# A change to a kernel

A Trainium2 kernel in raw Bass. Each change is traced through the code before it is run; then its result is given, and at the end why.

## The inputs

From the reference program:

~~~python
kernel_name = 'mk_metaformer_d2_conv_nchw2048_r4_3d731f'
~~~

The reference program's inputs, by name, type and shape:

~~~text
x: float32 [16, 512, 24, 12]
L0_conv_pe_W: float32 [512, 192]
L0_conv_pe_b: float32 [192]
L0_conv_ln_g: float32 [192]
L0_conv_ln_b: float32 [192]
L0_conv_in_W: float32 [192, 768]
L0_conv_conv_w: float32 [384, 1, 3]
L0_conv_conv_b: float32 [384]
L0_conv_xproj_W: float32 [384, 80]
L0_conv_dt_W: float32 [48, 384]
L0_conv_dt_b: float32 [384]
L0_conv_A_log: float32 [384, 16]
L0_conv_D_param: float32 [384]
L0_conv_out_W: float32 [384, 512]
L0_ffn_gate_up_proj: float32 [4, 512, 1024]
L0_ffn_down_proj: float32 [4, 512, 512]
L1_conv_pe_W: float32 [512, 192]
L1_conv_pe_b: float32 [192]
L1_conv_ln_g: float32 [192]
L1_conv_ln_b: float32 [192]
L1_conv_in_W: float32 [192, 768]
L1_conv_conv_w: float32 [384, 1, 3]
L1_conv_conv_b: float32 [384]
L1_conv_xproj_W: float32 [384, 80]
L1_conv_dt_W: float32 [48, 384]
L1_conv_dt_b: float32 [384]
L1_conv_A_log: float32 [384, 16]
L1_conv_D_param: float32 [384]
L1_conv_out_W: float32 [384, 512]
L1_ffn_router_gate: float32 [8, 512]
L1_ffn_expert_gate_up: float32 [8, 512, 512]
L1_ffn_expert_down: float32 [8, 256, 512]
~~~

## The kernel

This version passes the check below. Parts that the changes do not touch are left out, as marked.

~~~python
from contextlib import ExitStack
import concourse.bass as bass
import numpy as np
from concourse import mybir
P = 128
B, CH, H, W = 16, 512, 24, 12
S = H * W
T = B * S
KC = CH // P
HID, INNER, NS, RANK = 192, 384, 16, 48
HH = HID // 2
JC = INNER // P
L = 9
NT = B * L
TT = NT // 2
IB = B // 2
ROWT = S // 3
NROW = T // ROWT
XG = 8
GR = 6
NG = NROW // GR
XR = 3 * GR
TILES = T // P
E0, I0 = 4, 512
E1, I1 = 8, 256
CN = 288
NC = T // E0 // CN
EJ = TILES // E0
PIECE = 1024
PE0 = KC * (2 * I0 + CH) // PIECE
PE1 = (KC * 2 * I1 + 2 * CH) // PIECE
NP0, NP1 = E0 * PE0, E1 * PE1
MT = 2 * TILES + E1
ZT = 4
XSR = 4
GRING = 4
TB = (6, 7, 0)
def metaformer(nc, x, c_mat, c_ind, c_up, c_rout, pe_W, vec_hid, in_W, vec_inner, a_log, xproj, dt_W, out_W,
               w_ffn, router, out):
    f32, f32r, i32 = mybir.dt.float32, mybir.dt.float32r, mybir.dt.int32
    ALU, ACT, AX = mybir.AluOpType, mybir.ActivationFunctionType, mybir.AxisListType
    ds = bass.ds
    bc_dram = nc.dram_tensor("bc_dram", (2, 2 * NS, NT), f32, kind="Internal").ap()
    stat_dram = nc.dram_tensor("stat_dram", (2, E0, EJ * P), f32, kind="Internal").ap()
    xs_dram = nc.dram_tensor("xs_dram", (MT * P, CH), f32, kind="Internal").ap()
    y_dram = nc.dram_tensor("y_dram", (MT * P, CH), f32, kind="Internal").ap()
    ctx = ExitStack()
    with ctx:
        def sb(name, shape, dt=f32, life=ctx):
            return life.enter_context(nc.sbuf_tensor("sb_" + name, shape, dt))
        def sem(name):
            return ctx.enter_context(nc.semaphore(name))
        X = sb("X", [P, KC, T])
        mats = sb("mats", [P, 3, P])
        ident, ones, triu = mats[:, 0, :], mats[:, 1, :], mats[:, 2, :]
        eps = sb("eps", [P, 2])
        zero = sb("zero", [P, P])
        raw = sb("raw", [P, 2, PIECE])
        MV = sb("MV", [P, NROW, 2])
        ST6 = sb("ST6", [P, 2, GR, 6])
        SD = sb("SD", [P, NROW])
        RS = sb("RS", [P, NROW])
        PS = ctx.enter_context(nc.psum_tensor("ps", [P, 8, 512], f32))
        mix = ExitStack()
        before = nc.sbuf_bytes_remaining
        score = sb("score", [P, 2, TILES], f32, mix)
        pos = sb("pos", [P, 2, TILES], i32, mix)
        tile_expert = sb("tile_expert", [P, MT], i32, mix)
        tile_end = sb("tile_end", [P, E1], i32, mix)
        kept = before - nc.sbuf_bytes_remaining
        tables = ExitStack()
        R = {n: sb("R_" + n, [P, TILES, E1], f32, tables)
             for n in ("log", "e", "p", "oh1", "oh2", "t", "O", "pe")}
        q36 = {n: sb("q_" + n, [P, TILES], f32, tables) for n in ("mx", "sm", "rs", "m1", "m2", "k", "den", "pf")}
        scT = {n: sb("s_" + n, [P, E1, TILES], f32, tables) for n in ("tot", "inc", "exc", "cmp")}
        tables_end = nc.sbuf_bytes_remaining
        tables.close()
        gH = sb("gH", [TT, 2, CH], f32r, mix)
        gL = sb("gL", [TT, 2, CH], f32r, mix)
        upM = sb("upM", [TT, IB, S], f32r, mix)
        assert nc.sbuf_bytes_remaining <= tables_end
        MR = sb("MR", [P, 2 * TILES], f32, mix)
        statT = sb("statT", [2 * TILES, P], f32, mix)
        rw = sb("rw", [P, KC, E1], f32, mix)
        wbar = sb("wbar", [P, E1], f32, mix)
        body = ExitStack()
        mterm = sb("mterm", [P, NT], f32, body)
        pT = sb("pT", [P, KC, NT], f32, body)
        peW = sb("peW", [P, KC, HID], f32, body)
        vhid = sb("vhid", [TT, 3, HID], f32, body)
        inW = sb("inW", [HH, 2, 2 * INNER], f32, body)
        vinn = sb("vinn", [P, JC, 6], f32, body)
        alog = sb("alog", [P, JC, NS], f32, body)
        xpW = sb("xpW", [P, JC, RANK + 2 * NS], f32, body)
        dtW = sb("dtW", [RANK, INNER], f32, body)
        outW = sb("outW", [P, JC, CH], f32, body)
        tk = sb("tk", [TT, 2, HID], f32, body)
        mvh = sb("mvh", [TT, 2, 2], f32, body)
        sth = sb("sth", [TT, 2, 6], f32, body)
# ... lines 100 to 116 left out
        RI = sb("RI", [ROWT, NROW, 3], f32, patch)
        RM = sb("RM", [ROWT, NROW, 3], f32, patch)
        upS = sb("upS", [TT, IB, S], f32, patch)
        patch.close()
        scan_at = nc.sbuf_bytes_remaining
        db = sb("db", [P, 2, NS, NT], f32, body)
        hs = sb("hs", [P, NS, NT], f32, body)
        Bb = sb("Bb", [P, 2 * NS, NT], f32, body)
        a1 = sb("a1", [P, 2, NS, NT], f32, body)
        body.close()
        moe_in = ExitStack()
        XN = sb("XN", [P, TILES, CH], f32, moe_in)
        rout = sb("rout", [P, E1 + TILES + MT + E1 * TILES], f32, moe_in)
        e8 = {n: sb("e_" + n, [P, E1], f32, moe_in) for n in ("nt", "end", "base")}
        tcmp = sb("tcmp", [P, MT, E1 - 1], f32, moe_in)
        texp = sb("texp", [P, MT], f32, moe_in)
        nmr = sb("nmr", [P, TILES], f32, moe_in)
        moe_in_end = nc.sbuf_bytes_remaining
        moe_in.close()
        mix.close()
        ffn0 = ExitStack()
        w0 = [None, sb("w0_1", [P, 2, PE0 * PIECE], f32r, ffn0)]
        rmb = sb("rmb", [P, 2, CN], f32, ffn0)
        xr = sb("xr", [P, KC, CN], f32, ffn0)
        sg = sb("sg", [P, 2, CN], f32, ffn0)
        sb("pad0", [P, (nc.sbuf_bytes_remaining - scan_at) // 4], f32, ffn0)
        w0[0] = sb("w0_0", [P, 2, PE0 * PIECE], f32r, ffn0)
        xnH = sb("xnH", [P, KC, CN], f32r, ffn0)
        xnL = sb("xnL", [P, KC, CN], f32r, ffn0)
        itH = sb("itH", [P, KC, CN], f32r, ffn0)
        itL = sb("itL", [P, KC, CN], f32r, ffn0)
        ffn0.close()
        ffn1 = ExitStack()
# ... lines 150 to 174 left out
        x_loaded = [sem(f"x_loaded_{g}") for g in range(XG)]
        mixw, upm = sem("mix_weights"), sem("up_matrix")
        tp_ready, xtok_ready = sem("tp_ready"), sem("xtok_ready")
        st_done, mv_done, sd_ready = sem("st_done"), sem("mv_done"), sem("sd_ready")
# ... lines 179 to 187 left out
        a1_zero, scanned = sem("a1_zero"), sem("scanned")
        y_ready, og_ready, gh_ready, g_ready = sem("y_ready"), sem("og_ready"), sem("gh_ready"), sem("g_ready")
        up_ready, up_added = sem("up_ready"), sem("up_added")
        lt_ready, lt_free, lst_done, lmv_done = sem("lt_ready"), sem("lt_free"), sem("lst_done"), sem("lmv_done")
        lsd_ready, mr_ready = sem("lsd_ready"), sem("mr_ready")
        mrT, statT_ready, stats_out = sem("mrT"), sem("statT_ready"), sem("stats_out")
        dve = sem("dve_step")
        raw_loaded, split_step = [sem(f"raw_loaded_{r}") for r in range(2)], sem("split_step")
        w0_ready = sem("w0_ready")
        rm_loaded, rm_free, xr_done = sem("rm_loaded"), sem("rm_free"), sem("xr_done")
        xn_ready = sem("xn_ready")
        gu_ready, gu_free, sg_ready, sg_free = sem("gu_ready"), sem("gu_free"), sem("sg_ready"), sem("sg_free")
        it_step, it_ready = sem("it_step"), sem("it_ready")
        dn_ready, dn_free = sem("dn_ready"), sem("dn_free")
        wb_ready, wb_sb, rw_ready = sem("wb_ready"), sem("wb_sb"), sem("rw_ready")
        logit_ready, r_e, r_O, r_pre, r_tot = (sem("logit_ready"), sem("router_exp"), sem("router_onehot"),
                                               sem("router_prefix"), sem("router_totals"))
        routed, rexp_in, xnorm, nmr_ready = sem("routed"), sem("rexp_in"), sem("xnorm"), sem("nmr_ready")
        scattered = sem("scattered")
        w1_ready, slot_free = sem("w1_ready"), sem("slot_free")
        xs_loaded = [sem(f"xs_loaded_{r}") for r in range(XSR)]
        t_ready, xt_hi, xt_ready = sem("t_ready"), sem("xt_hi"), sem("xt_ready")
        g_up, sgt_ready, h_ready = sem("g_up"), sem("sgt_ready"), sem("h_ready")
        th_ready, ht_hi, ht_ready = sem("th_ready"), sem("ht_hi"), sem("ht_ready")
        d_ready, y_out, y_stored = sem("d_ready"), sem("y_out"), [sem("y_stored_0"), sem("y_stored_1")]
        g_loaded = [sem(f"g_loaded_{r}") for r in range(GRING)]
        gs_ready, gt_ready = sem("gs_ready"), sem("gt_ready")
        f_ready, f_added, stored = sem("f_ready"), sem("f_added"), sem("stored")
        def behind(engine, signal, i):
            if not isinstance(i, int) or i >= 2:
                engine.wait_ge(signal, i - 1)
        def images_before(tokens):
            return -(-tokens // S)
        block = ctx.enter_context(nc.Block())
        @block.sync
        def _(sp):
            sp.dma_start(mats[:, :, :], c_mat).then_inc(consts, 16)
            def load_mix_weights(l):
                for dst, src in ((ind[:, :], c_ind), (peW[:, :, :], pe_W[l]), (inW[:, :, :], in_W[l]),
                                 (vinn[:, :, :], vec_inner[l]), (alog[:, :, :], a_log[l]),
                                 (xpW[:, :, :], xproj[l]), (dtW[:, :], dt_W[l]), (outW[:, :, :], out_W[l])):
                    sp.dma_start(dst, src).then_inc(mixw, 16)
                sp.dma_start(vhid[:, :, :], vec_hid[l:l + 1].broadcast_to((TT, 3, HID))).then_inc(mixw, 16)
                sp.dma_start(upS[:, :, :], c_up).then_inc(mixw, 16)
            def exchange(l):
                sp.wait_ge(bc_ready, l + 1)
                sp.dma_start(bc_dram[l], bc[:, :]).then_inc(bc_out, 16)
                sp.wait_ge(bc_out, l * 16 + 16)
                sp.wait_ge(p_ready, l * 2 + 2)
                sp.dma_start(Bb[:, :, :], bc_dram[l:l + 1].broadcast_to((P, 2 * NS, NT))).then_inc(bc_in, 16)
            for b in range(B):
                if b == 2:
# ... lines 240 to 244 left out
            zrow = xs_dram.rearrange("(m p z) c -> m p (z c)", z=ZT, p=P)
            with sp.Fori(0, MT // ZT) as m:
                sp.dma_start(zrow[ds(m, 1)].rearrange("m p (a c) -> p (m a) c", c=P),
                             zero[:, :].unsqueeze(1).broadcast_to((P, ZT * CH // P, P))).then_inc(filled, 16)
            sp.wait_ge(statT_ready, 1)
            sp.dma_start(stat_dram.rearrange("a e (j t) -> (a e j) t", t=P), statT[:, :]).then_inc(stats_out, 16)
            sp.wait_ge(stats_out, 16)
            with sp.Fori(0, E0) as e:
                for c in range(NC):
                    sp.wait_ge(rm_free, e * NC + c + 1)
                    sp.dma_start(rmb[:, :, :],
                                 stat_dram[:, ds(e, 1), c * CN:(c + 1) * CN].rearrange("a e n -> e a n")
                                 .broadcast_to((P, 2, CN))).then_inc(rm_loaded, 16)
            sp.wait_ge(dn_free, E0 * NC + 1)
            load_mix_weights(1)
            sp.dma_start(rw[:, :, :], router).then_inc(upm, 16)
            exchange(1)
            sp.wait_ge(up_added, 2 * B + 2 * B)
            sp.wait_ge(g_ready, 2 + 2)
            sp.dma_start(rout[:, :], c_rout).then_inc(upm, 16)
            sp.wait_ge(scattered, 16 * 2 * TILES)
            xs_t = xs_dram.rearrange("(m p) c -> m p c", p=P)
            y_t = y_dram.rearrange("(m p) c -> m p c", p=P)
            def load(i, r):
                if not isinstance(i, int):
                    sp.wait_ge(t_ready, i - (XSR - 1))
                sp.dma_start(xs[:, r:r + 1, :], xs_t[i:i + 1].rearrange("m p c -> p m c") if isinstance(i, int)
                             else xs_t[ds(i, 1)].rearrange("m p c -> p m c")).then_inc(xs_loaded[r], 16)
            def store(i, r):
                sp.wait_ge(y_out, i + 1)
                sp.dma_start(y_t[ds(i, 1)].rearrange("m p c -> p m c"), ysb[:, r:r + 1, :]).then_inc(y_stored[r], 16)
            for i in range(XSR):
                load(i, i)
# ... lines 278 to 289 left out
        def _(pool):
            def split(p, dst_h, dst_l):
                r = p % 2
                pool.wait_ge(raw_loaded[r], 16 * (p // 2 + 1))
                pool.tensor_copy(dst_h, raw[:, r, :]).then_inc(split_step, 1)
                pool.wait_ge(split_step, 2 * p + 1)
                pool.tensor_tensor(dst_l, raw[:, r, :], dst_h.bitcast(f32), ALU.subtract).then_inc(split_step, 1)
                pool.wait_ge(split_step, 2 * p + 2)
                if p + 2 < NP0 + NP1:
                    pool.dma_start(raw[:, r, :], w_ffn[p + 2]).then_inc(raw_loaded[r], 16)
            def scan_inputs(l):
                pool.wait_ge(du_ready, l + 1)
                pool.wait_ge(bc_in, l * 16 + 16)
                for j in range(JC):
                    if j >= 2:
                        pool.wait_ge(scanned, l * JC + j - 1)
                    pool.tensor_tensor(db[:, j % 2, :, :], du[:, j:j + 1, :].broadcast_to((P, NS, NT)),
                                       Bb[:, 0:NS, :], ALU.mult).then_inc(db_ready, 1)
            pool.dma_start(raw[:, 0, :], w_ffn[0]).then_inc(raw_loaded[0], 16)
            pool.dma_start(raw[:, 1, :], w_ffn[1]).then_inc(raw_loaded[1], 16)
            scan_inputs(0)
            pool.wait_ge(y_ready, 1)
            for e in range(E0):
                if e == 1:
# ... lines 314 to 321 left out
            def split_expert(e):
                for q in range(PE1):
                    split(NP0 + e * PE1 + q, *(w1[:, 1 - e % 2, a, 2 * q:2 * q + 2, :].rearrange("p k n -> p (k n)")
                                               for a in range(2)))
                pool.sem_inc(w1_ready, 1)
            pool.wait_ge(y_ready, 2)
            split_expert(0)
            pool.wait_ge(routed, 2)
            pool.wait_ge(filled, 16 * (MT // ZT))
            for t in range(TILES):
                pool.wait_ge(xnorm, t + 1)
                for k in range(2):
                    pool.indirect_dma_start(
                        xs_dram, bass.IndirectOffsetOnAxis(ap=pos[:, k, t:t + 1], axis=0), XN[:, t, :], None)\
                        .then_inc(scattered, 16)
            pool.wait_ge(scattered, 16 * 2 * TILES)
# ... lines 338 to 353 left out
        def _(pe):
            def pool_patches(l, g):
                pe.wait_ge(ri_ready, l * 2 * NG + 2 * (g + 1))
                for t in range(g * GR, (g + 1) * GR):
                    for k in range(KC):
                        pe.matmul(PS[:, 4 + k // 2, (k % 2) * NT + 3 * t:(k % 2) * NT + 3 * t + 3],
                                  xtok[:, t % XR, k * P:(k + 1) * P], RI[:, t, :], start=True, stop=True)
                pe.matmul(PS[:, 3, 3 * g * GR:3 * (g + 1) * GR], ones[0:ROWT, :],
                          RM[:, g * GR:(g + 1) * GR, :].rearrange("p t a -> p (t a)"), start=True, stop=True)\
                    .then_inc(pooled, 1)
# ... lines 364 to 381 left out
            def mixer(l):
                pe.wait_ge(mixw, l * 160 + 160)
                pe.wait_ge(p_ready, l * 2 + 2)
                for tt in range(2):
                    for k in range(KC):
                        last = pe.matmul(PS[0:TT, tt, 0:HID], pT[:, k, tt * TT:(tt + 1) * TT], peW[:, k, :],
                                         start=k == 0, stop=k == KC - 1)
                last.then_inc(tok_ready, 1)
                pe.wait_ge(tk_ready, l + 1)
                for tt in range(2):
                    for h in range(2):
                        last = pe.transpose(PS[0:HH, 2, h * NT + tt * TT:h * NT + (tt + 1) * TT],
                                            tk[:, tt, h * HH:(h + 1) * HH], ident[0:TT, 0:TT])
                last.then_inc(tkT, 1)
                pe.wait_ge(tT_ready, l + 1)
                pe.wait_ge(mterm_ready, l + 1)
                pe.wait_ge(p_ready, l * 2 + 2)
                for m in range(2 * JC):
                    for h in range(2):
                        last = pe.matmul(PS[:, 3 + m // JC, (m % JC) * NT:(m % JC + 1) * NT],
                                         inW[:, h, m * P:(m + 1) * P], tT[:, h, :], start=h == 0, stop=h == 1)
                    if m % JC == JC - 1:
                        last.then_inc(xz_ready, 1)
                pe.wait_ge(u_ready, l + 1)
                for j in range(JC):
                    last = pe.matmul(PS[0:2 * NS, 5, 0:NT], xpW[:, j, RANK:], uu[:, j, :],
                                     start=j == 0, stop=j == JC - 1)
                last.then_inc(dbc_ready, 1)
                for j in range(JC):
                    last = pe.matmul(PS[0:RANK, 6, 0:NT], xpW[:, j, 0:RANK], uu[:, j, :],
                                     start=j == 0, stop=j == JC - 1)
                last.then_inc(dbc_ready, 1)
                pe.wait_ge(dl_ready, l + 1)
                for j in range(JC):
                    last = pe.matmul(PS[:, 7, j * NT:(j + 1) * NT], dtW[:, j * P:(j + 1) * P], dl[:, :],
                                     start=True, stop=True)
                last.then_inc(dt_ready, 1)
                for j in range(JC):
                    pe.wait_ge(hc_ready, l * JC + j + 1)
                    for n in range(NS):
                        last = pe.matmul(PS[:, 2, j * NT:(j + 1) * NT], ident, a1[:, j % 2, n, :],
                                         start=n == 0, stop=n == NS - 1)
                    last.then_inc(ysum, 1)
                pe.wait_ge(y_ready, l + 1)
                for tt in range(2):
                    for j in range(JC):
                        last = pe.matmul(PS[0:TT, tt, :], yy[:, j, tt * TT:(tt + 1) * TT], outW[:, j, :],
                                         start=j == 0, stop=j == JC - 1)
                last.then_inc(og_ready, 1)
            def upsample(l, b):
                for half in range(2):
                    if b:
                        pe.wait_ge(up_added, l * 2 * B + 2 * (b - 1) + half + 1)
                    for k in (2 * half, 2 * half + 1):
                        for g, first in ((gH, True), (gL, False)):
                            last = pe.matmul(PS[:, 2 + k, 0:S], g[:, b // IB, k * P:(k + 1) * P],
                                             upM[:, b % IB, :], start=first, stop=not first)
                    last.then_inc(up_ready, 1)
            def tile_transposes(l, q, view):
                if q >= len(TB):
                    pe.wait_ge(lt_free, l * TILES + q - len(TB) + 1)
                for k in range(KC):
                    last = pe.transpose(PS[:, TB[q % len(TB)], k * P:(k + 1) * P], view(k), ident)
                last.then_inc(lt_ready, 1)
            pe.wait_ge(consts, 16)
            patches(0)
# ... lines 448 to 450 left out
            for b in range(B):
                upsample(0, b)
                while q < TILES and images_before(E0 * P * (q // E0 + 1)) <= b:
                    pe.wait_ge(up_added, 2 * images_before(E0 * P * (q // E0 + 1)))
                    tile_transposes(0, q, lambda k: Xe[:, k, q % E0, (q // E0) * P:(q // E0 + 1) * P])
                    q += 1
            while q < TILES:
                pe.wait_ge(up_added, 2 * images_before(E0 * P * (q // E0 + 1)))
                tile_transposes(0, q, lambda k: Xe[:, k, q % E0, (q // E0) * P:(q // E0 + 1) * P])
                q += 1
            pe.wait_ge(mr_ready, 2)
            pe.transpose(PS[0:2 * TILES, 2, 0:P], MR[:, :], ident).then_inc(mrT, 1)
            def three(out_ap, wl, wh, xl, xh, start, stop):
                pe.matmul(out_ap, wh, xh, start=start, stop=False)
                pe.matmul(out_ap, wl, xh, start=False, stop=False)
                return pe.matmul(out_ap, wh, xl, start=False, stop=stop)
            pe.wait_ge(statT_ready, 1)
            with pe.Fori(0, E0 // 2) as ee:
# ... lines 469 to 487 left out
                                last = three(PS[:, 4 + h, 0:CN], w0[s][:, 1, o:o + P], w0[s][:, 0, o:o + P],
                                             itL[:, k, :], itH[:, k, :], k == 0, k == KC - 1)
                        last.then_inc(dn_ready, 1)
            patches(1)
            mixer(1)
            pe.wait_ge(upm, 16)
            pe.wait_ge(gh_ready, 1 + 1)
            pe.wait_ge(g_ready, 2 + 2)
            for k in range(KC):
                last = pe.matmul(PS[:, 1, 0:E1], ones, rw[:, k, :], start=k == 0, stop=k == KC - 1)
            last.then_inc(wb_ready, 1)
            pe.wait_ge(rw_ready, 1)
            pe.wait_ge(g_ready, 2 + 2)
            def router_tile(t):
                pe.wait_ge(up_added, 2 * B + 2 * images_before(P * (t + 1)))
                tile_transposes(1, t, lambda k: X[:, k, t * P:(t + 1) * P])
                for k in range(KC):
                    last = pe.matmul(PS[:, 1, t * E1:(t + 1) * E1], X[:, k, t * P:(t + 1) * P], rw[:, k, :],
                                     start=k == 0, stop=k == KC - 1)
                return last
            t = 0
            for b in range(B):
                upsample(1, b)
                while t < TILES and images_before(P * (t + 1)) <= b:
                    router_tile(t)
                    t += 1
            while t < TILES:
                last = router_tile(t)
                t += 1
            last.then_inc(logit_ready, 1)
            pe.wait_ge(r_O, 1)
            O = R["O"][:, :, :].rearrange("p t e -> p (t e)")
            pe.matmul(PS[:, 2, 0:TILES * E1], triu, O, start=True, stop=True).then_inc(r_pre, 1)
            pe.matmul(PS[:, 3, 0:TILES * E1], ones, O, start=True, stop=True).then_inc(r_pre, 1)
            pe.wait_ge(routed, 2)
            def transposes(i, turn, r, s):
                pe.wait_ge(xs_loaded[r], 16 * turn + 16)
                behind(pe, xt_ready, i)
                for k in range(KC):
                    last = pe.transpose(PS[:, s, k * P:(k + 1) * P], xs[:, r, k * P:(k + 1) * P], ident)
                last.then_inc(t_ready, 1)
            def slot_of(i):
                e = pe.value_load(tile_expert[0:1, i:i + 1] if isinstance(i, int) else tile_expert[0:1, ds(i, 1)],
                                  min_val=0, max_val=E1 - 1)
                return e, (e + 1) % 2
            def gate_up(i, s, slot, ks):
                for k in ks:
                    wh = w1[:, ds(slot, 1), 0, k, :]
                    wl = w1[:, ds(slot, 1), 1, k, :]
                    pe.matmul(PS[:, 2 + s, :], xtH[:, s, k, :], wh, start=k == 0, stop=False)
                    pe.matmul(PS[:, 2 + s, :], xtL[:, s, k, :], wh, start=False, stop=False)
                    last = pe.matmul(PS[:, 2 + s, :], xtH[:, s, k, :], wl, start=False, stop=k == KC - 1)
                return last
            def hidden_transposes(i, s):
                pe.wait_ge(h_ready, i + 1)
                behind(pe, ht_ready, i)
                for k in range(2):
                    last = pe.transpose(PS[:, 4 + s, k * P:(k + 1) * P], hh[:, s, k * P:(k + 1) * P], ident)
                last.then_inc(th_ready, 1)
            def down(i, s, slot):
                pe.wait_ge(ht_ready, i + 1)
                behind(pe, y_out, i)
                for k in range(2):
                    wh = w1[:, ds(slot, 1), 0, KC + k, :]
                    wl = w1[:, ds(slot, 1), 1, KC + k, :]
                    pe.matmul(PS[:, 6 + s, :], htH[:, s, k, :], wh, start=k == 0, stop=False)
                    pe.matmul(PS[:, 6 + s, :], htL[:, s, k, :], wh, start=False, stop=False)
                    last = pe.matmul(PS[:, 6 + s, :], htH[:, s, k, :], wl, start=False, stop=k == 1)
                last.then_inc(d_ready, 1)
# ... lines 557 to 570 left out
            transposes(0, 0, 0, 0)
            step(0, 0, 1, 0, first=True)
            for i in (1, 2, 3):
                step(i, i % 2, (i + 1) % XSR, (i + 1) // XSR)
# ... lines 575 to 581 left out
            for t in range(TILES):
# ... lines 583 to 585 left out
                for k in range(KC):
                    last = pe.transpose(PS[:, t % 4, k * P:(k + 1) * P], gt[:, t % 2, k * P:(k + 1) * P], ident)
                last.then_inc(f_ready, 1)
        @block.scalar
        def _(act):
            def patch_sd(l, g):
                act.wait_ge(mv_done, l * NROW + GR * (g + 1))
                act.activation(SD[0:ROWT, g * GR:(g + 1) * GR], MV[0:ROWT, g * GR:(g + 1) * GR, 1], ACT.Sqrt,
                               bias=eps[0:ROWT, 0:1]).then_inc(sd_ready, 1)
            def patches(l):
                for g in range(NG):
                    for t in range(g * GR, (g + 1) * GR):
                        act.wait_ge(tp_ready, l * NROW + t + 1)
                        if t >= XR and t % GR == 0:
                            act.wait_ge(pooled, l * NG + g - 2)
                        act.activation(xtok[:, t % XR, :], PS[0:ROWT, t % 3, :], ACT.Copy).then_inc(xtok_ready, 1)
                    if g:
                        patch_sd(l, g - 1)
                patch_sd(l, NG - 1)
                act.wait_ge(pooled, l * NG + NG)
                act.activation(mterm[:, :], PS[:, 3, 0:NT], ACT.Copy).then_inc(mterm_ready, 1)
            def mixer(l):
                act.wait_ge(var_h, l * 2 + 2)
                act.activation(sdh[:, :], mvh[:, :, 1], ACT.Sqrt, bias=eps[0:TT, 1:2]).then_inc(sd_h, 1)
                act.wait_ge(tkT, l + 1)
                act.activation(tT[:, :, :], PS[0:HH, 2, 0:2 * NT].rearrange("p (h t) -> p h t", h=2), ACT.Copy)\
                    .then_inc(tT_ready, 1)
                act.wait_ge(acc_ready, l + 1)
                act.activation(uu[:, :, :], acc[:, :, :], ACT.Silu).then_inc(u_ready, 1)
                act.wait_ge(xz_ready, l * 2 + 2)
                act.activation(sz[:, :, :], PS[:, 4, 0:JC * NT].rearrange("p (j t) -> p j t", j=JC), ACT.Silu)\
                    .then_inc(z_ready, 1)
                act.wait_ge(mixw, l * 160 + 160)
                act.activation(negA[:, :, :], alog[:, :, :], ACT.Exp).then_inc(ea_ready, 1)
                act.wait_ge(ab_ready, l + 1)
                act.activation(ab[:, :, :], ab[:, :, :], ACT.Exp, scale=-1.0).then_inc(ex_done, 1)
                act.wait_ge(ex_done, l * 2 + 1)
                act.activation(ab[:, :, :], ab[:, :, :], ACT.Ln, bias=1.0).then_inc(ex_done, 1)
                act.wait_ge(na_ready, l + 1)
                act.wait_ge(sp_ready, l + 1)
                act.wait_ge(a1_zero, l + 1)
                for j in range(JC):
                    if j >= 2:
                        act.wait_ge(ysum, l * JC + j - 1)
                    for n in range(NS):
                        last = act.activation(a1[:, j % 2, n, :].rearrange("p (b t) -> p b t", t=L)[:, :, 1:],
                                              delta[:, j, :].rearrange("p (b t) -> p b t", t=L)[:, :, 1:],
                                              ACT.Identity, scale=negA[:, j, n:n + 1], bias=1.0)
                    last.then_inc(a1_ready, 1)
                act.wait_ge(og_ready, l + 1)
                act.activation(gH[:, :, :], PS[0:TT, 0:2, :], ACT.Copy).then_inc(gh_ready, 1)
            patches(0)
            mixer(0)
            act.wait_ge(lmv_done, TILES)
            act.activation(SD[:, 0:TILES], MV[:, 0:TILES, 1], ACT.Sqrt, bias=eps[:, 1:2]).then_inc(lsd_ready, 1)
            act.wait_ge(mrT, 1)
            act.activation(statT[:, :], PS[0:2 * TILES, 2, 0:P], ACT.Copy).then_inc(statT_ready, 1)
            act.wait_ge(statT_ready, 1)
            act.wait_ge(stats_out, 16)
            with act.Fori(0, E0 * NC) as n:
                for m in range(KC):
                    act.wait_ge(gu_ready, n * KC + m + 1)
                    act.wait_ge(sg_free, n * KC + m + 1)
                    act.activation(sg[:, m % 2, :], PS[:, 2 * (m % 2), 0:CN], ACT.Silu).then_inc(sg_ready, 1)
            patches(1)
            mixer(1)
            act.wait_ge(wb_ready, 1)
            act.activation(wbar[:, :], PS[:, 1, 0:E1], ACT.Copy, scale=1.0 / CH).then_inc(wb_sb, 1)
            act.wait_ge(g_ready, 2 + 2)
            for t in range(TILES):
                act.wait_ge(lt_ready, TILES + t + 1)
                act.activation(XN[:, t, :], PS[:, TB[t % len(TB)], :], ACT.Copy).then_inc(lt_free, 1)
            act.wait_ge(lmv_done, TILES + TILES)
            act.activation(SD[:, 0:TILES], MV[:, 0:TILES, 1], ACT.Sqrt, bias=eps[:, 1:2]).then_inc(lsd_ready, 1)
            act.wait_ge(rexp_in, 1)
            act.activation(R["e"][:, :, :], R["t"][:, :, :], ACT.Exp).then_inc(r_e, 1)
            act.wait_ge(r_pre, 2)
            act.activation(scT["tot"][:, :, :], PS[:, 3, 0:TILES * E1].rearrange("p (t e) -> p e t", e=E1), ACT.Copy)\
                .then_inc(r_tot, 1)
            act.wait_ge(nmr_ready, 1)
            for t in range(TILES):
                act.activation(XN[:, t, :], XN[:, t, :], ACT.Identity, scale=RS[:, t:t + 1], bias=nmr[:, t:t + 1])\
                    .then_inc(xnorm, 1)
            def x_hi(i, s):
                act.wait_ge(t_ready, i + 1)
                behind(act, g_up, i)
                act.activation(xtH[:, s, :, :], PS[:, s, :].rearrange("p (k n) -> p k n", n=P), ACT.Copy)\
                    .then_inc(xt_hi, 1)
            def silu(i, s):
                act.wait_ge(g_up, i + 1)
                behind(act, h_ready, i)
                act.activation(sgt[:, s, :], PS[:, 2 + s, 0:512:2], ACT.Silu).then_inc(sgt_ready, 1)
            def h_hi(i, s):
                act.wait_ge(th_ready, i + 1)
                behind(act, d_ready, i)
                act.activation(htH[:, s, :, :], PS[:, 4 + s, 0:2 * P].rearrange("p (k n) -> p k n", n=P), ACT.Copy)\
                    .then_inc(ht_hi, 1)
            def y_copy(i, s, turn):
                act.wait_ge(d_ready, i + 1)
                if turn is not None:
                    act.wait_ge(y_stored[s], turn * 16)
                act.activation(ysb[:, s, :], PS[:, 6 + s, :], ACT.Copy).then_inc(y_out, 1)
            def step(i, s, turn, first=False, last=False):
                if not last:
                    x_hi(i + 1, 1 - s)
                if not first:
                    h_hi(i - 1, 1 - s)
                silu(i, s)
                if not first:
                    y_copy(i - 1, 1 - s, turn)
            act.wait_ge(scattered, 16 * 2 * TILES)
            x_hi(0, 0)
            step(0, 0, None, first=True)
            step(1, 1, None)
            step(2, 0, None)
# ... lines 701 to 704 left out
            step(MT - 2, 0, MT // 2 - 2)
            step(MT - 1, 1, MT // 2 - 1, last=True)
            h_hi(MT - 1, 1)
            y_copy(MT - 1, 1, MT // 2 - 1)
            for t in range(TILES):
                act.wait_ge(g_loaded[t % GRING], 32 * (t // GRING + 1))
                if t >= 2:
                    act.wait_ge(gt_ready, t - 1)
                act.activation(gs[:, t % 2, :], g1[:, t % GRING, :], ACT.Copy, scale=score[:, 0, t:t + 1])\
                    .then_inc(gs_ready, 1)
        @block.vector
        def _(v):
            steps = [0]
            def link(ins):
                steps[0] += 1
                ins.then_inc(dve, 1)
                v.wait_ge(dve, steps[0])
            def count(ins):
                steps[0] += 1
                return ins.then_inc(dve, 1)
            link(v.memset(zero[:, :], 0.0))
            link(v.memset(eps[:, 0:1], 1e-6))
            link(v.memset(eps[:, 1:2], 1e-5))
            def patch_weights(l, g):
                sl = slice(g * GR, (g + 1) * GR)
                v.wait_ge(mv_done, l * NROW + (g + 1) * GR)
                v.wait_ge(sd_ready, l * NG + g + 1)
                link(v.reciprocal(RS[0:ROWT, sl], SD[0:ROWT, sl]))
                ins = v.tensor_tensor(RI[:, sl, :], RS[0:ROWT, sl].unsqueeze(2).broadcast_to((ROWT, GR, 3)),
                                      ind[:, :].unsqueeze(1).broadcast_to((ROWT, GR, 3)), ALU.mult)
                ins.then_inc(ri_ready, 1)
                v.wait_ge(ri_ready, l * 2 * NG + 2 * g + 1)
                v.tensor_tensor(RM[:, sl, :], RI[:, sl, :],
                                MV[0:ROWT, sl, 0].unsqueeze(2).broadcast_to((ROWT, GR, 3)), ALU.mult)\
                    .then_inc(ri_ready, 1)
# ... lines 740 to 758 left out
            def mixer(l):
# ... lines 760 to 809 left out
                for j in range(JC):
# ... lines 811 to 817 left out
                    v.tensor_tensor_scan(flat(hs[:, :, :]), flat(a1[:, j % 2, :, :]), flat(db[:, j % 2, :, :]), 0.0,
                                         ALU.mult, ALU.add).then_inc(scanned, 1)
                    v.wait_ge(scanned, l * JC + j + 1)
                    v.tensor_tensor(a1[:, j % 2, :, :], hs[:, :, :], Bb[:, NS:, :], ALU.mult).then_inc(hc_ready, 1)
# ... lines 822 to 826 left out
                v.wait_ge(z_ready, l + 1)
                v.tensor_tensor(yy[:, :, :], yy[:, :, :], sz[:, :, :], ALU.mult).then_inc(y_ready, 1)
                v.wait_ge(gh_ready, l + 1)
                v.tensor_tensor(gL[:, :, :], PS[0:TT, 0:2, :], gH[:, :, :].bitcast(f32), ALU.subtract)\
                    .then_inc(g_ready, 1)
                v.wait_ge(g_ready, l * 2 + 2)
            def add_upsampled(l, b):
                for half in range(2):
                    v.wait_ge(up_ready, l * 2 * B + 2 * b + half + 1)
                    dst = X[:, 2 * half:2 * half + 2, b * S:(b + 1) * S]
                    v.tensor_tensor(dst, dst, PS[:, 2 + 2 * half:4 + 2 * half, 0:S], ALU.add).then_inc(up_added, 1)
            def token_stats(l, q, src, at, read):
                v.bn_stats(ST6[:, (q // GR) % 2, q % GR, :], src).then_inc(read, 1)
                if q % GR == GR - 1:
                    v.wait_ge(read, q + 1)
                    for i in range(q + 1 - GR, q + 1):
                        v.bn_aggr(MV[:, at(i), :], ST6[:, (i // GR) % 2, i % GR, :]).then_inc(lmv_done, 1)
            def first_stats(q):
                v.wait_ge(lt_ready, q + 1)
                token_stats(0, q, PS[:, TB[q % len(TB)], :], lambda i: (i % E0) * EJ + i // E0, lt_free)
            patches(0)
            mixer(0)
# ... lines 849 to 865 left out
            def normalise(n, r):
                v.wait_ge(rm_loaded, n * 16 + 16)
                e, c = n // NC, n % NC
                src = Xe[:, :, ds(e, 1), ds(c * CN, CN)].rearrange("p k e n -> p k (e n)") \
                    if not isinstance(n, int) else Xe[:, :, e, c * CN:(c + 1) * CN]
                v.tensor_tensor(xr[:, :, :], src, rmb[:, 0:1, :].broadcast_to((P, KC, CN)), ALU.mult)\
                    .then_inc(xr_done, 1)
                v.wait_ge(xr_done, n * 2 + 1)
                v.tensor_tensor(xr[:, :, :], xr[:, :, :], rmb[:, 1:2, :].broadcast_to((P, KC, CN)), ALU.subtract)\
                    .then_inc(xr_done, 1)
                v.wait_ge(xr_done, n * 2 + 2)
# ... lines 877 to 880 left out
                v.wait_ge(it_step, n * (2 * KC + 1) + 1)
                v.tensor_tensor(xnL[:, :, :], xr[:, :, :], xnH[:, :, :].bitcast(f32), ALU.subtract)\
                    .then_inc(xn_ready, 1)
                v.wait_ge(xn_ready, n + 1)
            def chunk(n, r, last=False):
                e, c = n // NC, n % NC
                for m in range(KC):
# ... lines 888 to 892 left out
                    v.wait_ge(it_step, n * (2 * KC + 1) + (2 * m + 2))
                    v.tensor_tensor(itL[:, m, :], sg[:, m % 2, :], itH[:, m, :].bitcast(f32), ALU.subtract)\
                        .then_inc(it_step, 1)
                    v.wait_ge(it_step, n * (2 * KC + 1) + (2 * m + 3))
# ... lines 897 to 900 left out
                v.wait_ge(dn_ready, n + 1)
                dst = Xe[:, :, ds(e, 1), ds(c * CN, CN)].rearrange("p k e n -> p k (e n)") \
                    if not isinstance(n, int) else Xe[:, :, e, c * CN:(c + 1) * CN]
                v.tensor_tensor(dst, dst, PS[:, 4:8, 0:CN], ALU.add).then_inc(dn_free, 1)
            normalise(0, 0)
            with v.Fori(0, E0 * NC // 2 - 1) as nn:
                for r in range(2):
                    chunk(nn * 2 + r, r)
            chunk(E0 * NC - 2, 0)
            chunk(E0 * NC - 1, 1, last=True)
            v.wait_ge(dn_free, E0 * NC + 1)
            patches(1)
            mixer(1)
            v.wait_ge(wb_sb, 1)
            v.wait_ge(upm, 16)
            v.tensor_tensor(rw[:, :, :], rw[:, :, :], wbar[:, :].unsqueeze(1).broadcast_to((P, KC, E1)), ALU.subtract)\
                .then_inc(rw_ready, 1)
            t = 0
            for b in range(B):
                add_upsampled(1, b)
                while t < TILES and images_before(P * (t + 1)) <= b:
                    v.wait_ge(lt_free, TILES + t + 1)
                    token_stats(1, t, XN[:, t, :], lambda i: i, lst_done)
                    t += 1
            while t < TILES:
                v.wait_ge(lt_free, TILES + t + 1)
                token_stats(1, t, XN[:, t, :], lambda i: i, lst_done)
                t += 1
            v.wait_ge(lmv_done, 2 * TILES)
            v.wait_ge(lsd_ready, 2)
            link(v.reciprocal(RS[:, 0:TILES], SD[:, 0:TILES]))
            v.scalar_tensor_tensor(nmr[:, :], MV[:, 0:TILES, 0], -1.0, RS[:, 0:TILES], ALU.mult, ALU.mult)\
                .then_inc(nmr_ready, 1)
            full = (P, TILES, E1)
            by_tile = lambda ap: ap.unsqueeze(2).broadcast_to(full)
            by_expert = lambda ap: ap.unsqueeze(1).broadcast_to(full)
            A = {n: ap[:, :, :] for n, ap in R.items()}
            Q = {n: ap[:, :] for n, ap in q36.items()}
            v.wait_ge(logit_ready, 1)
            v.wait_ge(upm, 32)
            link(v.tensor_tensor(A["log"], PS[:, 1, 0:TILES * E1].rearrange("p (t e) -> p t e", e=E1),
                                 by_tile(RS[:, 0:TILES]), ALU.mult))
            link(v.tensor_reduce(Q["mx"], A["log"], AX.X, ALU.max))
            v.tensor_tensor(A["t"], A["log"], by_tile(Q["mx"]), ALU.subtract).then_inc(rexp_in, 1)
            v.wait_ge(r_e, 1)
            link(v.tensor_reduce(Q["sm"], A["e"], AX.X, ALU.add))
            link(v.reciprocal(Q["rs"], Q["sm"]))
            link(v.tensor_tensor(A["p"], A["e"], by_tile(Q["rs"]), ALU.mult))
            def best(m, onehot):
                link(v.tensor_reduce(m, A["p"], AX.X, ALU.max))
                link(v.tensor_tensor(A["t"], A["p"], by_tile(m), ALU.is_equal))
                link(v.tensor_tensor(A["t"], A["t"], by_expert(w8), ALU.mult))
                link(v.tensor_reduce(Q["k"], A["t"], AX.X, ALU.max))
                link(v.tensor_tensor(onehot, by_expert(w8), by_tile(Q["k"]), ALU.is_equal))
            best(Q["m1"], A["oh1"])
            link(v.scalar_tensor_tensor(A["p"], A["oh1"], -2.0, A["p"], ALU.mult, ALU.add))
            best(Q["m2"], A["oh2"])
            v.tensor_tensor(A["O"], A["oh1"], A["oh2"], ALU.add).then_inc(r_O, 1)
            link(v.tensor_tensor(Q["den"], Q["m1"], Q["m2"], ALU.add))
            link(v.reciprocal(Q["den"], Q["den"]))
            link(v.tensor_tensor(score[:, 0, :], Q["m1"], Q["den"], ALU.mult))
            link(v.tensor_tensor(score[:, 1, :], Q["m2"], Q["den"], ALU.mult))
            v.wait_ge(r_tot, 1)
            tot, inc, exc, cmp = (scT[n][:, :, :] for n in ("tot", "inc", "exc", "cmp"))
            nt, end, base = (e8[n][:, :] for n in ("nt", "end", "base"))
            flat = lambda ap: ap.rearrange("p e t -> p (e t)")
            link(v.tensor_tensor_scan(flat(inc), jmask, flat(tot), 0.0, ALU.mult, ALU.add))
            link(v.tensor_tensor(exc, inc, tot, ALU.subtract))
            link(v.tensor_tensor(cmp, inc[:, :, TILES - 1:TILES].broadcast_to((P, E1, TILES)),
                                 j128.unsqueeze(1).broadcast_to((P, E1, TILES)), ALU.is_gt))
            link(v.tensor_reduce(nt, cmp, AX.X, ALU.add))
            link(v.tensor_tensor_scan(end, one8, nt, 0.0, ALU.mult, ALU.add))
            link(v.tensor_tensor(base, end, nt, ALU.subtract))
            link(v.tensor_scalar(base, base, float(P), None, ALU.mult))
            link(v.tensor_scalar(tile_end[:, :], end, 1.0, None, ALU.max))
            link(v.tensor_tensor(tcmp[:, :, :], end[:, 0:E1 - 1].unsqueeze(1).broadcast_to((P, MT, E1 - 1)),
                                 iMT.unsqueeze(2).broadcast_to((P, MT, E1 - 1)), ALU.is_le))
            link(v.tensor_reduce(texp[:, :], tcmp[:, :, :], AX.X, ALU.add))
            link(v.tensor_copy(tile_expert[:, :], texp[:, :]))
            v.wait_ge(r_pre, 2)
            link(v.tensor_tensor(A["pe"], PS[:, 2, 0:TILES * E1].rearrange("p (t e) -> p t e", e=E1),
                                 exc.rearrange("p e t -> p t e"), ALU.add))
            link(v.tensor_tensor(A["pe"], A["pe"], by_expert(base), ALU.add))
            for k, oh in enumerate(("oh1", "oh2")):
                link(v.tensor_tensor(A["t"], A["pe"], A[oh], ALU.mult))
                link(v.tensor_reduce(Q["pf"], A["t"], AX.X, ALU.add))
                link(v.tensor_copy(pos[:, k, :], Q["pf"]))
                v.sem_inc(routed, 1)
            def x_lo(i, s):
                v.wait_ge(xt_hi, i + 1)
                v.tensor_tensor(xtL[:, s, :, :], PS[:, s, :].rearrange("p (k n) -> p k n", n=P),
                                xtH[:, s, :, :].bitcast(f32), ALU.subtract).then_inc(xt_ready, 1)
            def hidden(i, s):
                v.wait_ge(sgt_ready, i + 1)
                behind(v, th_ready, i)
                v.tensor_tensor(hh[:, s, :], sgt[:, s, :], PS[:, 2 + s, 1:512:2], ALU.mult).then_inc(h_ready, 1)
            def h_lo(i, s):
                v.wait_ge(ht_hi, i + 1)
                v.tensor_tensor(htL[:, s, :, :], PS[:, 4 + s, 0:2 * P].rearrange("p (k n) -> p k n", n=P),
                                htH[:, s, :, :].bitcast(f32), ALU.subtract).then_inc(ht_ready, 1)
            def step(i, s, first=False, last=False):
                if not last:
                    x_lo(i + 1, 1 - s)
                if not first:
                    h_lo(i - 1, 1 - s)
                hidden(i, s)
            v.wait_ge(scattered, 16 * 2 * TILES)
            x_lo(0, 0)
            step(0, 0, first=True)
            step(1, 1)
            with v.Fori(1, MT // 2 - 1) as g:
                for s in range(2):
                    step(g * 2 + s, s)
            step(MT - 2, 0)
            step(MT - 1, 1, last=True)
            h_lo(MT - 1, 1)
            def add_out(t):
                v.wait_ge(f_ready, t + 1)
                dst = X[:, :, t * P:(t + 1) * P]
                v.tensor_tensor(dst, dst, PS[:, t % 4, :].rearrange("p (k n) -> p k n", n=P), ALU.add)\
                    .then_inc(f_added, 1)
            for t in range(TILES):
# ... lines 1023 to 1025 left out
                v.scalar_tensor_tensor(gt[:, t % 2, :], g2[:, t % GRING, :], score[:, 1, t:t + 1], gs[:, t % 2, :],
                                       ALU.mult, ALU.add).then_inc(gt_ready, 1)
                if t:
                    add_out(t - 1)
            add_out(TILES - 1)
def bilinear():
    def axis(n):
        at = np.maximum((np.arange(n, dtype=np.float32) + np.float32(0.5)) * np.float32(3 / n) - np.float32(0.5), 0)
        i0 = np.minimum(np.floor(at).astype(np.int32), 2)
        i1 = np.minimum(i0 + 1, 2)
        w = at - i0.astype(np.float32)
        m = np.zeros((3, n), np.float32)
        for o in range(n):
            m[i0[o], o] += 1 - w[o]
            m[i1[o], o] += w[o]
        return m
    return np.einsum("ay,bx->abyx", axis(H), axis(W)).reshape(L, S)
def constants():
    mats = np.stack([np.eye(P), np.ones((P, P)), np.triu(np.ones((P, P)), 1)], 1).astype(np.float32)
    token = np.arange(ROWT)
    ind = (((token % W) // (W // 3))[:, None] == np.arange(3)).astype(np.float32) / (H // 3 * W // 3)
    up = np.zeros((IB, L, IB, S), np.float32)
    for b in range(IB):
        up[b, :, b] = bilinear()
    mask = np.ones((E1, TILES), np.float32)
    mask[:, 0] = 0
    row = np.concatenate([E1 - np.arange(E1), P * np.arange(TILES), np.arange(MT), mask.ravel()]).astype(np.float32)
    return {"c_mat": mats, "c_ind": ind, "c_up": up.reshape(TT, IB, S), "c_rout": np.tile(row, (P, 1))}
def kernel(**inputs):
    import concourse.bacc as bacc
    from concourse.bass_utils import run_bass_kernel_spmd
    def both(name):
        return [np.asarray(inputs[f"L{l}_conv_{name}"]) for l in range(2)]
    def rows(a, n):
        return a.reshape(n, a.shape[0] // n, *a.shape[1:]).swapaxes(0, 1)
# ... lines 1061 to 1074 left out
    def pieces(a, n):
        e, r, c = a.shape
        return a.reshape(e, n, r // (n * P), P, c).swapaxes(2, 3).reshape(e, n, P, PIECE)
# ... lines 1078 to 1083 left out
    for name, a in arrays.items():
        a = np.ascontiguousarray(a)
        data[f"in_{name}"] = a
        args.append(nc.dram_tensor(f"in_{name}", a.shape, mybir.dt.from_np(a.dtype), kind="ExternalInput").ap())
    args.append(nc.dram_tensor("out_x", (B, CH, S), mybir.dt.float32, kind="ExternalOutput").ap())
# ... lines 1089 to 1092 left out
~~~

## The check

Each version is built for the chip and then run in the instruction-level simulator with its race detector on. The run must end, and the outputs must be finite and agree with the reference within bounds. A version can fail by a data race, a semaphore race, a deadlock, NaN or inf, wrong values, a read of memory that it has not written, or a refusal by the build. The simulator fills memory that was never written with NaN and refuses most reads of bytes that still belong to an earlier tile.

## Change 1, to the kernel above

~~~diff
--- before.py
+++ after.py
@@ -35,6 +35,8 @@
 XSR = 4
 GRING = 4
 TB = (6, 7, 0)
+RB = (6, 0)
+RC = 256
 def metaformer(nc, x, c_mat, c_ind, c_up, c_rout, pe_W, vec_hid, in_W, vec_inner, a_log, xproj, dt_W, out_W,
                w_ffn, router, out):
     f32, f32r, i32 = mybir.dt.float32, mybir.dt.float32r, mybir.dt.int32
@@ -81,7 +83,6 @@
         assert nc.sbuf_bytes_remaining <= tables_end
         MR = sb("MR", [P, 2 * TILES], f32, mix)
         statT = sb("statT", [2 * TILES, P], f32, mix)
-        rw = sb("rw", [P, KC, E1], f32, mix)
         wbar = sb("wbar", [P, E1], f32, mix)
         body = ExitStack()
         mterm = sb("mterm", [P, NT], f32, body)
@@ -131,6 +132,9 @@
         tcmp = sb("tcmp", [P, MT, E1 - 1], f32, moe_in)
         texp = sb("texp", [P, MT], f32, moe_in)
         nmr = sb("nmr", [P, TILES], f32, moe_in)
+        eyeR = sb("eyeR", [P, KC, P + E1], f32, moe_in)
+        rw = eyeR[:, :, P:]
+        logits = sb("logits", [P, TILES, E1], f32, moe_in)
         moe_in_end = nc.sbuf_bytes_remaining
         moe_in.close()
         mix.close()
@@ -200,7 +204,7 @@
         it_step, it_ready = sem("it_step"), sem("it_ready")
         dn_ready, dn_free = sem("dn_ready"), sem("dn_free")
         wb_ready, wb_sb, rw_ready = sem("wb_ready"), sem("wb_sb"), sem("rw_ready")
-        logit_ready, r_e, r_O, r_pre, r_tot = (sem("logit_ready"), sem("router_exp"), sem("router_onehot"),
+        logits_ready, r_e, r_O, r_pre, r_tot = (sem("logits_ready"), sem("router_exp"), sem("router_onehot"),
                                                sem("router_prefix"), sem("router_totals"))
         routed, rexp_in, xnorm, nmr_ready = sem("routed"), sem("rexp_in"), sem("xnorm"), sem("nmr_ready")
         scattered = sem("scattered")
@@ -216,6 +220,8 @@
         def behind(engine, signal, i):
             if not isinstance(i, int) or i >= 2:
                 engine.wait_ge(signal, i - 1)
+        def router_banks(t):
+            return PS[:, RB[t % 2]:RB[t % 2] + 2, :].rearrange("p b (h n) -> p (b h) n", n=RC)
         def images_before(tokens):
             return -(-tokens // S)
         block = ctx.enter_context(nc.Block())
@@ -257,8 +263,9 @@
                                  .broadcast_to((P, 2, CN))).then_inc(rm_loaded, 16)
             sp.wait_ge(dn_free, E0 * NC + 1)
             load_mix_weights(1)
-            sp.dma_start(rw[:, :, :], router).then_inc(upm, 16)
             exchange(1)
+            sp.wait_ge(y_ready, 2)
+            sp.dma_start(rw, router).then_inc(upm, 16)
             sp.wait_ge(up_added, 2 * B + 2 * B)
             sp.wait_ge(g_ready, 2 + 2)
             sp.dma_start(rout[:, :], c_rout).then_inc(upm, 16)
@@ -500,11 +507,14 @@
             pe.wait_ge(g_ready, 2 + 2)
             def router_tile(t):
                 pe.wait_ge(up_added, 2 * B + 2 * images_before(P * (t + 1)))
-                tile_transposes(1, t, lambda k: X[:, k, t * P:(t + 1) * P])
+                if t >= 2:
+                    pe.wait_ge(lt_free, TILES + t - 1)
+                    pe.wait_ge(logits_ready, t - 1)
                 for k in range(KC):
-                    last = pe.matmul(PS[:, 1, t * E1:(t + 1) * E1], X[:, k, t * P:(t + 1) * P], rw[:, k, :],
-                                     start=k == 0, stop=k == KC - 1)
-                return last
+                    at = k % 2 * RC
+                    last = pe.matmul(PS[:, RB[t % 2] + k // 2, at:at + P + E1], X[:, k, t * P:(t + 1) * P],
+                                     eyeR[:, k, :], start=True, stop=True)
+                last.then_inc(lt_ready, 1)
             t = 0
             for b in range(B):
                 upsample(1, b)
@@ -512,9 +522,8 @@
                     router_tile(t)
                     t += 1
             while t < TILES:
-                last = router_tile(t)
+                router_tile(t)
                 t += 1
-            last.then_inc(logit_ready, 1)
             pe.wait_ge(r_O, 1)
             O = R["O"][:, :, :].rearrange("p t e -> p (t e)")
             pe.matmul(PS[:, 2, 0:TILES * E1], triu, O, start=True, stop=True).then_inc(r_pre, 1)
@@ -654,7 +663,8 @@
             act.wait_ge(g_ready, 2 + 2)
             for t in range(TILES):
                 act.wait_ge(lt_ready, TILES + t + 1)
-                act.activation(XN[:, t, :], PS[:, TB[t % len(TB)], :], ACT.Copy).then_inc(lt_free, 1)
+                act.activation(XN[:, t, :].rearrange("p (k n) -> p k n", n=P), router_banks(t)[:, :, 0:P], ACT.Copy)\
+                    .then_inc(lt_free, 1)
             act.wait_ge(lmv_done, TILES + TILES)
             act.activation(SD[:, 0:TILES], MV[:, 0:TILES, 1], ACT.Sqrt, bias=eps[:, 1:2]).then_inc(lsd_ready, 1)
             act.wait_ge(rexp_in, 1)
@@ -913,18 +923,23 @@
             mixer(1)
             v.wait_ge(wb_sb, 1)
             v.wait_ge(upm, 16)
-            v.tensor_tensor(rw[:, :, :], rw[:, :, :], wbar[:, :].unsqueeze(1).broadcast_to((P, KC, E1)), ALU.subtract)\
+            link(v.tensor_copy(eyeR[:, :, 0:P], ident.unsqueeze(1).broadcast_to((P, KC, P))))
+            v.tensor_tensor(rw, rw, wbar[:, :].unsqueeze(1).broadcast_to((P, KC, E1)), ALU.subtract)\
                 .then_inc(rw_ready, 1)
+            def router_tile(t):
+                v.wait_ge(lt_ready, TILES + t + 1)
+                v.tensor_reduce(logits[:, t, :], router_banks(t)[:, :, P:P + E1].rearrange("p k e -> p e k"), AX.X,
+                                ALU.add).then_inc(logits_ready, 1)
+                v.wait_ge(lt_free, TILES + t + 1)
+                token_stats(1, t, XN[:, t, :], lambda i: i, lst_done)
             t = 0
             for b in range(B):
                 add_upsampled(1, b)
                 while t < TILES and images_before(P * (t + 1)) <= b:
-                    v.wait_ge(lt_free, TILES + t + 1)
-                    token_stats(1, t, XN[:, t, :], lambda i: i, lst_done)
+                    router_tile(t)
                     t += 1
             while t < TILES:
-                v.wait_ge(lt_free, TILES + t + 1)
-                token_stats(1, t, XN[:, t, :], lambda i: i, lst_done)
+                router_tile(t)
                 t += 1
             v.wait_ge(lmv_done, 2 * TILES)
             v.wait_ge(lsd_ready, 2)
@@ -936,9 +951,9 @@
             by_expert = lambda ap: ap.unsqueeze(1).broadcast_to(full)
             A = {n: ap[:, :, :] for n, ap in R.items()}
             Q = {n: ap[:, :] for n, ap in q36.items()}
-            v.wait_ge(logit_ready, 1)
+            v.wait_ge(logits_ready, TILES)
             v.wait_ge(upm, 32)
-            link(v.tensor_tensor(A["log"], PS[:, 1, 0:TILES * E1].rearrange("p (t e) -> p t e", e=E1),
+            link(v.tensor_tensor(A["log"], logits[:, :, :],
                                  by_tile(RS[:, 0:TILES]), ALU.mult))
             link(v.tensor_reduce(Q["mx"], A["log"], AX.X, ALU.max))
             v.tensor_tensor(A["t"], A["log"], by_tile(Q["mx"]), ALU.subtract).then_inc(rexp_in, 1)
~~~

### Trace

1. The diff in order.
   - Constants `RB = (6, 0)` and `RC = 256` are added.
   - `rw` leaves `mix`. `eyeR` [P,4,136] and `logits` [P,36,8] join `moe_in`, and `rw` becomes `eyeR[:, :, P:]`.
   - `logit_ready` becomes `logits_ready`.
   - `router_banks(t)` views two PSUM banks as four 256-column parts.
   - The `rw` DMA moves behind `exchange(1)` and `y_ready` 2.
   - PE's `router_tile` does one 136-wide matmul per k into banks 6,7 or 0,1, with new waits.
   - ACT copies the transposed part to `XN`.
   - DVE builds the identity part, reduces the logit parts into `logits`, and reads `logits` later.

2. Sizes. `eyeR` takes 4·136·4 = 2176 B and `logits` 36·8·4 = 1152 B; 128 B leave `mix`. Net growth is small. The lines that place `ffn1` are left out, so neither a total nor an overlap with `w1` can be formed.

3. Could the early `rw` DMA hit live `body` bytes? In `moe_in`, `eyeR` follows `XN` (73728 B), `rout` (8+36+80+288 words = 1648 B), `e8` (96), `tcmp` (2240), `texp` (320) and `nmr` (144), so it starts about 78176 B in. The printed body tensors before the omitted ones total about 25 KB, and the scan group adds 64512 B, so this offset lies late in `body`. The exact tenant depends on left-out lines. `Bb` is read by DVE before each `hc_ready`. `a1` is read by PE before `ysum`. `y_ready` 2 comes from the DVE multiply after those products; the lines that consume `ysum` are partly left out. `outW` and `yy`, which PE reads after `y_ready`, are much earlier allocations as far as `outW` is printed. Nothing printed opens a race here.

4. Who writes `eyeR` before PE reads it? SP loads the last 8 columns of each k (`upm` 16). PE waits `upm` 16, computes the wbar sum in bank 1 and raises `wb_ready`. ACT copies it and raises `wb_sb`. DVE waits both `wb_sb` and `upm` 16. Its `link(v.tensor_copy(eyeR[:, :, 0:P], ...))` waits on its own completion, then the subtraction raises `rw_ready`. PE waits `rw_ready` 1 before any router tile. All 136 columns are written, and the old `rw` reads by PE are finished before the in-place subtraction. This closes.

5. Does the moved DMA stall SP? `y_ready` 2 needs mixer(1), whose broadcast input comes from `exchange(1)`, issued earlier on SP. The DMA then precedes `up_added` 64, and PE needs it before upsample(1). No cycle. `upm` reaches 16 from `rw` and 32 from `rout`, with `rout` issued only after `up_added` 64, which itself depends on `rw_ready`. No mixed increments.

6. Matmul geometry. For t=0: k=0 bank 6 columns 0..135, k=1 bank 6 columns 256..391, k=2 and k=3 the same in bank 7. For t=1: banks 0 and 1. Is the second `start=True` in one bank harmful? The Trainium skill's PSUM page states that `first_mm` clears bits and not data, and that nothing is lost where nothing accumulates. Each output is one complete group, and 392 ≤ 512, so values stay. The partial logits are summed by DVE over k: the view `p k e -> p e k` reduces its last axis of 4 and leaves 8 values, matching `logits[:, t, :]`.

7. Bank reuse. Before t=0, banks 6 and 7 held the mixer's `dbc` and `dt`; before t=1, banks 0 and 1 held the out projection and wbar. PE waits `g_ready` 4 and `rw_ready` 1, which put the `gH`/`gL` and wbar reads behind. At t=2 PE needs `lt_free` 36+1 and `logits_ready` 1, both from tile 0. At t=18 it needs 53 and 17, so tile 16 is through both readers. At t=35 it needs 70 and 34, tile 33. Writes against old reads are ordered. Upsample uses banks 2 to 5 only.

8. Deadlock? In each pass b, DVE runs `add_upsampled(1, b)` and then its tiles; PE runs `upsample(1, b)` and then the same tiles. A tile admitted at b needs images 0..b-1 added, and DVE did those in earlier passes. Tile t needs DVE only through t-2. ACT needs only `lt_ready`. DVE's `lt_free` wait of 36+t+1 follows ACT's copy of the same tile. No cycle; the final `logits_ready` 36 arrives.

9. What orders the two readers of one tile? ACT: `act.wait_ge(lt_ready, TILES + t + 1)`, then `router_banks(t)[:, :, 0:P]`. DVE: `v.wait_ge(lt_ready, TILES + t + 1)`, then `router_banks(t)[:, :, P:P + E1]`. Both wait for the same value. For t=0 that is 37, and both then read banks 6 and 7 on all partitions. DVE's `lt_free` wait stands after its reduction, not before, and ACT never waits on `logits_ready`. For t=1 the pair meets in banks 0 and 1, and so on through t=35.

10. Do disjoint columns excuse this? The PSUM page says that ScalarE and VectorE reading the same bank and quadrant together raise `PSUM_COLLISION`, reads against reads included and at disjoint columns too, and can return wrong data. In the old layer-1 code ACT alone read the transposed bank and DVE took `XN` after `lt_free`; `gL`, `x_lo`, `hidden` and `h_lo` also wait for ACT's read first. The new DVE reduction is the one printed same-bank pair without that edge.

11. The remaining places. `A["log"]` reads `logits` after `logits_ready` 36, and PE's later writes to banks 0 and 1 wait on `routed`. `XN` is read after `lt_free`. These close.

12. Weighing. Data flow, counts and values hold. The one fault found is the unordered ACT and DVE access to the same PSUM banks, first at tile 0. It harms only if the two overlap in time, and it is a read against a read, so a detector that wants a write would let it through. Because bank conflicts count among the data races, the forecast is a race, with substantial doubt.

Verdict before the run: it fails with a data race (chance of passing: 45 in 100).

### Result

The version failed with a data race.

~~~text
PsumBankConflict: PSUM bank conflict (core 0): Activation READ(ps) and the earlier DVE READ(ps) both use PSUM bank 6, partitions 0-31, and nothing orders them: the earlier instruction is DVE instruction #718 and engine Activation is only synchronized with DVE instructions through #715.
Prior Instruction I-7207 : DVE TensorReduce wait:S[lt_ready]>=37 out=[dt.float32@sb_logits_set:[[288, 128], [1, 8]]] in=[dt.float32@ps_set+3200:[[4096, 128], [1, 8], [256, 4]]] op=AluOpType.add axis=AxisListType.X  update:S[logits_ready]++1
Current Instruction I-5702 : ACT Activation wait:S[lt_ready]>=37 out=[dt.float32@sb_XN_set:[[18432, 128], [1, 512]]] in=[dt.float32@ps_set+3072:[[4096, 128], [256, 4], [1, 128]], 0, 1, 0] func=ActivationFunctionType.Copy  update:S[lt_free]++1
~~~

## Why change 1 failed

Another version passed the same check. Against the failing version:

~~~diff
--- before.py
+++ after.py
@@ -508,7 +508,6 @@
             def router_tile(t):
                 pe.wait_ge(up_added, 2 * B + 2 * images_before(P * (t + 1)))
                 if t >= 2:
-                    pe.wait_ge(lt_free, TILES + t - 1)
                     pe.wait_ge(logits_ready, t - 1)
                 for k in range(KC):
                     at = k % 2 * RC
@@ -927,10 +926,9 @@
             v.tensor_tensor(rw, rw, wbar[:, :].unsqueeze(1).broadcast_to((P, KC, E1)), ALU.subtract)\
                 .then_inc(rw_ready, 1)
             def router_tile(t):
-                v.wait_ge(lt_ready, TILES + t + 1)
+                v.wait_ge(lt_free, TILES + t + 1)
                 v.tensor_reduce(logits[:, t, :], router_banks(t)[:, :, P:P + E1].rearrange("p k e -> p e k"), AX.X,
                                 ALU.add).then_inc(logits_ready, 1)
-                v.wait_ge(lt_free, TILES + t + 1)
                 token_stats(1, t, XN[:, t, :], lambda i: i, lst_done)
             t = 0
             for b in range(B):
~~~

DVE and ACT read the same PSUM banks with no edge between them. In `router_tile`, DVE runs `v.wait_ge(lt_ready, TILES + t + 1)` and at once the `tensor_reduce` over `router_banks(t)[:, :, P:P + E1]`. ACT waits `act.wait_ge(lt_ready, TILES + t + 1)` and copies `[:, :, 0:P]`. At t=0 both wait for 37. ACT starts at element 3072 = 6·512, DVE at 3200 = 3072 + 128, so both begin in bank 6. DVE's `lt_free` wait comes only after its reduction, and ACT never waits on `logits_ready`. The message names I-7207 and I-5702, READ against READ.

In the kernel before the change, ACT alone read the transposed bank of each layer-1 tile; DVE took `XN` after `lt_free`.

The repair turns DVE's first wait into `v.wait_ge(lt_free, TILES + t + 1)`. ACT attaches `lt_free` to its copy, so the reduction begins only after that read has completed. This cures the conflict rather than silencing the check.

The deciding rule is in the Trainium skill's PSUM page and in the message: two engines on one bank and quadrant at once collide, even with two reads of disjoint columns. A chip would be harmed whenever the two overlap, which is likely as one signal releases both: error status 1004 and possibly wrong data (not run).

The trace in hindsight. Steps 9 and 10 decided it: the same `lt_ready` 37 releases both readers, and disjoint columns do not excuse them. Recounted and matching: 2176 and 1152 bytes, offset about 78176, scan group 64512, columns 256..391, and the waits 37/1, 53/17 and 70/34. Step 12's worry that "a detector that wants a write would let it through" was a guess about the checker; the result settles it, since a READ was reported against a READ. Steps 2 and 3 rested partly on left-out lines for space and for the tenant under `eyeR`. The passing version keeps that placement, so the check raised nothing there.

To carry over. When a change gives a second engine a read of a PSUM tile that another engine already reads, look for a semaphore edge between the two readers. A shared wait on the producer is no such edge, and disjoint columns of one bank and quadrant do not replace it.
